# A change to a kernel

A Trainium2 kernel in raw Bass. Each change is traced through the code before it is run; then its result is given, and at the end why.

## The inputs

From the reference program:

~~~python
kernel_name = 'mk_seq_postln_d1_jaxref_r2_ef2616'
_drawn_inputs = setup_inputs
def setup_inputs(seed: int=0):
    np.random.seed(seed)
    _w = jnp.asarray
    def _L0_attn_setup():
        import jax, jax.numpy as jnp
        import numpy as np
        B, N, D = (4, 2048, 512)
        H, M = (16, 128)
        DH = D // H
        def _feature_map(t, omega):
            t_omega = jnp.einsum('bhnd,dm->bhnm', t, omega)
            norm_sq = 0.5 * jnp.sum(t * t, axis=-1, keepdims=True)
            return jnp.exp(t_omega - norm_sq)
        key = jax.random.key(seed)
        ks = jax.random.split(key, 6)
        x = jax.random.normal(ks[0], (B, N, D), dtype=jnp.float32)
        Wqkv = jax.random.normal(ks[1], (D, 3 * D), dtype=jnp.float32) * 0.02
        bqkv = jnp.zeros((3 * D,), dtype=jnp.float32)
        Wout = jax.random.normal(ks[2], (D, D), dtype=jnp.float32) * 0.02
        bout = jnp.zeros((D,), dtype=jnp.float32)
        omega = jax.random.normal(ks[3], (DH, M), dtype=jnp.float32)
        return {'x': x, 'Wqkv': Wqkv, 'bqkv': bqkv, 'Wout': Wout, 'bout': bout, 'omega': omega}
    _L0_attn_in = _L0_attn_setup()
    def _L0_ffn_setup():
        import jax, jax.numpy as jnp
        import numpy as np
        R = 64
        key = jax.random.key(seed)
        k1, k2, k3 = jax.random.split(key, 3)
        B, S, D_IN, D_OUT = (8, 2048, 512, 512)
        x = jax.random.normal(k1, (B, S, D_IN), dtype=jnp.float32)
        weight = jax.random.normal(k2, (D_OUT, D_IN), dtype=jnp.float32) * (1.0 / np.sqrt(D_IN))
        disha = jax.random.normal(k3, (R, D_OUT), dtype=jnp.float32) * 0.01
        return {'x': x, 'weight': weight, 'disha': disha}
    _L0_ffn_in = _L0_ffn_setup()
    _d = {'L0_attn_x': _L0_attn_in['x'], 'L0_attn_Wqkv': _L0_attn_in['Wqkv'], 'L0_attn_bqkv': _L0_attn_in['bqkv'], 'L0_attn_Wout': _L0_attn_in['Wout'], 'L0_attn_bout': _L0_attn_in['bout'], 'L0_attn_omega': _L0_attn_in['omega'], 'L0_ffn_weight': _L0_ffn_in['weight'], 'L0_ffn_disha': _L0_ffn_in['disha']}
    _x0 = _d['L0_attn_x']
    _d['L0_attn_x'] = jax.random.normal(jax.random.fold_in(jax.random.key(seed), 1), (8, 2048, 512), dtype=_x0.dtype)
    del _x0
    return _d
def setup_inputs(seed=0):
    import zlib
    import numpy as np
    out = dict(_drawn_inputs(seed))
    spreads = {'L0_attn_bqkv': (0.0, 0.1), 'L0_attn_bout': (0.0, 0.1)}
    factors = {}
    for name, (base, spread) in spreads.items():
        noise = np.random.default_rng([zlib.crc32(name.encode()), seed]).standard_normal(out[name].shape)
        drawn = base * np.exp(spread * noise) if base else spread * noise
        out[name] = jnp.asarray(drawn.astype(out[name].dtype))
    for name, factor in factors.items():
        out[name] = (out[name] * factor).astype(out[name].dtype)
    return out
~~~

## The kernel

This version passes the check below. Parts that the changes do not touch are left out, as marked.

~~~python
from contextlib import ExitStack
import concourse.bass as bass
from concourse import mybir
F32 = mybir.dt.float32
F16 = mybir.dt.float16
BF16 = mybir.dt.bfloat16
ALU = mybir.AluOpType
ACT = mybir.ActivationFunctionType
B, N, D = 8, 2048, 512
H, M = 16, 128
DH = D // H
P = 128
CHUNK = 512
CPB = N // CHUNK
TPC = CHUNK // P
KB = D // P
G = D // P
HPG = H // G
HALF = CHUNK // 2
W1 = DH + 1
WS = 16.0
NORM_MIN = -60000.0
STACK = 98
MOVES = 16 * (3 * HPG + 2 * G)
LN_EPS = 1e-5
DEN_EPS = 1e-6
ORDER = """
KP0. KF7' KP0 QN' KF8' KV6' Z0' FF1'. KV7' FF1' AT2' KF9' KV8' KP1. NM6' KP1 KF10' NM7' WO2'. KV9'
WO2' AT3' QF0 KF11' KP2. Y2' KV10' Z1' KP2 QP0. KF12' KV11' QF1 QP0 WO3'. KV12' QF2 KF13' WO3' YT2'
KP3. KF14' QF3 KP3 KV13' QF4 KF15' QP1. KV14' Y3' QF5 KN QF6 QP1 FF2'. QF7 KV15' FF2' KFIN' VP0.
YT3' Z2' VP0 NM0 FF3'. FF3' NM1 VP1. AT0 NM2 VP1 QF8 Z3' KF0 NM3 QP2. QP2 KF1 WO0. KV0 QF9 WO0 KF2
VP2. AT1 KV1 QF10 Y0 VP2 KF3 QF11 WO1. QF12 YT0 KV2 QF13 WO1 QF14 QP3. KF4 QF15 XS QP3 KV3 Y1 VP3.
VP3 KV4 FF0. KF5 NM4 FF0 YT1 KV5 KF6 NM5
"""
ORDER_FIRST = """
KP0. KF7' KP0 KV6' KF8' KP1. KFIN' KV7' KF9' KP1 KV8' KF10' KV9' KP2. KF11' KP2 KF12' KV10' KP3.
KV11' KF13' KP3 KV12' KF14' KV13' KF15' KV14' QP0. QP0 KN VP0. QP1. QP1 VP0 QP2. KV15' QP2 VP1. VP1
VP2. QP3. XS QP3 VP2 KF0 KF1 VP3. KV0 KF2 VP3 KV1 KV2 KF3 KF4 KV3 KF5 KF6 KV4 KV5
"""
ORDER_LAST = """
# ... lines 41 to 46 left out
def pieces(text):
    out = []
    for word in text.split():
        kind = word.rstrip(".'0123456789")
        index = int(word[len(kind):].rstrip(".'") or 0)
        halved = kind in ("KP", "VP", "QP", "WO", "FF")
        out.append((kind, index, "first" if word.endswith(".") else "last" if halved else "all",
                    int("'" in word)))
    return out
def later(order, kinds):
    keyed = [(n + kinds.get(p[0], 0) + (0.5 if p[0] in kinds else 0), p) for n, p in enumerate(order)]
    return [p for _, p in sorted(keyed, key=lambda x: x[0])]
PE_ORDERS = [pieces(text) for text in (ORDER_FIRST, ORDER, ORDER_LAST)]
ENDED = [[p for p in order if p[2] != "first"] for order in PE_ORDERS]
DVE_LAGS = {"AT": 1, "FF": 1, "KF": 1, "KP": 1, "QF": 1, "QN": 2, "QP": 1, "VP": 1, "WO": 2, "YT": 2, "Z": 1}
DVE_ORDERS = [later(order, DVE_LAGS) for order in ENDED]
SP_ORDERS = 3 * [pieces("""
XT NRQ' ST0' ST1' STK LX1 LX0 NRK ST2' ST3' LX3 LX2 STQ
""")]
A_KINDS = ("KP", "VP", "KN", "KF", "KV", "KFIN", "XS", "XT", "STK", "NRK")
Q_KINDS = ("QP", "QN", "STQ", "NRQ")
def build(nc, xt, x, wqkv, bqk, bv, wout, bout, omega, wffn, disha, out):
    ctx = ExitStack()
    with ctx:
        def sb(name, shape, dt):
            return ctx.enter_context(nc.sbuf_tensor(name, shape, dt))
        def ps(name):
            return ctx.enter_context(nc.psum_tensor(name, [P, 512], F32))
        def sem(name):
            return ctx.enter_context(nc.semaphore(name))
        wqkv_hi, wqkv_lo = (sb(f"wqkv_{s}", [P, KB, 3 * D], F16) for s in ("hi", "lo"))
        wout_hi, wout_lo = (sb(f"wout_{s}", [P, KB, D], F16) for s in ("hi", "lo"))
        wffn_hi, wffn_lo = (sb(f"wffn_{s}", [P, KB, D], F16) for s in ("hi", "lo"))
        xt_f = sb("xt_f", [P, KB, CHUNK], F32)
        xt_hi, xt_lo = (sb(f"xt_{s}", [P, CPB, KB, CHUNK], F16) for s in ("hi", "lo"))
        t_hi = {s: sb(f"t_hi_{s}", [P, G, CHUNK], F16) for s in "kq"}
        t_lo = {s: sb(f"t_lo_{s}", [P, G, CHUNK], F16) for s in "kq"}
        half_norm = sb("half_norm", [P, 2, CHUNK], F16)
        stack = {s: sb(f"stack_{s}", [P, HPG, G, CHUNK], F16) for s in "kq"}
        squares = {s: sb(f"squares_{s}", [P, G, CHUNK], F32) for s in "kq"}
        k_feat = sb("k_feat", [P, 2, 512], F32)
        k_feat_lo = sb("k_feat_lo", [P, 2, 512], BF16)
        v_hi = sb("v_hi", [P, TPC, H, W1], F16)
        v_lo = sb("v_lo", [P, TPC, H, DH], F16)
        kv_hi = sb("kv_hi", [P, H, W1], BF16)
        kv_lo = sb("kv_lo", [P, H, W1], BF16)
        q_feat = sb("q_feat", [P, H, HALF], F32)
        q_feat_lo = sb("q_feat_lo", [P, H, HALF], BF16)
        den = sb("den", [P, 2, 8], F32)
        attn = sb("attn", [P, D], F32)
        at_hi, at_lo = (sb(f"at_{s}", [P, KB, P], F16) for s in ("hi", "lo"))
        yt_hi, yt_lo = (sb(f"yt_{s}", [P, 2, KB, P], F16) for s in ("hi", "lo"))
        rows = sb("rows", [P, TPC, D], F32)
        stats = sb("stats", [P, 2, 6], F32)
        mean_var = sb("mean_var", [P, 2, 2, 2], F32)
# ... lines 102 to 104 left out
        bias_qk16 = sb("bias_qk16", [P, 2 * G], F32)
        bias_v16 = sb("bias_v16", [P, D], F32)
        bias_out = sb("bias_out", [P, D], F32)
        omega_f = sb("omega_f", [P, M], F32)
        omega_s = sb("omega_s", [P, M], F16)
        norm_w = sb("norm_w", [P, 32], F32)
        ident = sb("ident", [P, P], F32)
        w_stage = q_feat[:, :, :].rearrange("p h n -> p (h n)").rearrange("p (s n) -> p s n", s=2)
        w_place = [w_stage[:, 0, 0:3 * D], w_stage[:, 1, 0:3 * D]] + \
            [squares[s][:, :, :].rearrange("p g n -> p (g n)")[:, 0:3 * D] for s in "kq"] + \
            [w_stage[:, 0, :], w_stage[:, 1, :]]
        kv_f = squares["k"][:, :, :].rearrange("p g n -> p (g n)")[:, 0:H * W1].rearrange(
            "p (h w) -> p h w", w=W1)
        k_feat_hi = k_feat[:, :, :].bitcast(BF16)[:, :, 1::2]
        q_feat_hi = q_feat[:, :, :].bitcast(BF16)[:, :, 1::2]
        kv_ps = [ps("kv_ps0"), ps("kv_ps1")]
        bank_a, bank_kf = ps("bank_a"), ps("bank_kf")
        bank_qf, bank_nm = ps("bank_qf"), ps("bank_nm")
        bank_x, bank_y = ps("bank_x"), ps("bank_y")
        def bank_of(b, kind, i):
            if kind in ("KP", "VP", "KN"):
                return bank_y if isinstance(b, int) and b == 0 and kind != "KN" and i % 2 else bank_a
            return bank_y if kind in ("WO", "FF") else bank_x
        def heads(bank):
            return bank[:, 0:8 * W1].rearrange("p (h w) -> p h w", w=W1)
        SETUP_JOBS = KB + 2
        names = """const_loaded w_hi w_ready pool_const dve_const setup kp_done vp_done kn_done kf_done kv_done
            k_hi k_sq k_lo v_hi_done v_lo_done kn_hi kn_lo k_exp kfl kfin fin_a fin_b fin_c k_stacked
            qp_done qn_done qf_done nm_done at_done wo_done yt_done ff_done q_hi q_sq q_lo qn_hi qn_lo
            q_exp qfl q_stacked den_done rec_done normed at_hi_done at_lo_done yt_hi_done yt_lo_done
            xb_done r1_done st1 ag1 var1 rstd1 y_done r2_done st2 ag2 var2 rstd2 z_done
            xt_loaded xt_hi_done xt_lo_done dve_waited sp_waited""".split()
        S = {n: sem(n) for n in names}
        w_loaded = [sem(f"w_loaded{n}") for n in range(SETUP_JOBS)]
        x_loaded = [sem(f"x_loaded{t}") for t in range(TPC)]
        stored = [sem(f"stored{t}") for t in range(TPC)]
        def wait(eng, name, value):
            if not isinstance(value, int) or value > 0:
                eng.wait_ge(S[name] if isinstance(name, str) else name, value)
        def chunk_of(b, c, kind, back=0):
            first = 0 if kind in A_KINDS else CPB - 1 if kind in Q_KINDS else CPB
            return CPB * b + c - back - first
        def runs(b, c, kind, back=0):
            return not isinstance(b, int) or 0 <= chunk_of(b, c, kind, back) < B * CPB
        def order_at(b):
            return 1 if not isinstance(b, int) else 0 if b <= 0 else 2 if b >= B else 1
        def slots(eng, orders, step):
            def slot(b, c):
                for kind, i, what, back in orders[order_at(b)]:
                    if runs(b, c, kind, back) and (kind != "KFIN" or (c - back) % CPB == CPB - 1):
                        step(b, c - back, kind, i, what)
            def iteration(b):
                for c in range(CPB):
                    slot(b, c)
            iteration(0)
            iteration(1)
            with eng.Fori(2, B) as b:
                iteration(b)
            iteration(B)
            slot(B, CPB)
        block = ctx.enter_context(nc.Block())
        @block.sync
        def _(sp):
            def load_xt(k):
                sp.dma_start(xt_f[:, :, :], xt[k, :, :, :]).then_inc(S["xt_loaded"], 16)
# ... lines 170 to 184 left out
            def carry():
                sp.sem_inc(S["sp_waited"], 1)
            def load_x(b, c, t, n):
                tile = TPC * n + t
                wait(sp, stored[t], 16 * n)
                carry()
                sp.dma_start(rows[:, t, :], x[tile if isinstance(b, int) else sp.snap(tile), :, :]
                             ).then_inc(x_loaded[t], 16)
            def store(b, c, t, n):
                tile = TPC * n + t
                wait(sp, "z_done", tile + 1)
                carry()
                sp.dma_start(out[tile if isinstance(b, int) else sp.snap(tile), :, :], rows[:, t, :]
                             ).then_inc(stored[t], 16)
            def stack_up(s, n, name):
                wait(sp, f"{s}_lo", G * (n + 1))
                carry()
                wait(sp, f"{s}f_done", 16 * n)
                for j in range(HPG):
                    for row, t in enumerate((t_hi[s], t_lo[s], t_hi[s])):
                        sp.dma_start(stack[s][DH * row:DH * (row + 1), j, :, :],
                                     t[DH * j:DH * (j + 1), :, :]).then_inc(S[name], 16)
            def stack_norms(s, n, name):
                wait(sp, f"{s}n_lo", n + 1)
                for g in range(G):
                    for r in range(2):
                        sp.dma_start(stack[s][96 + r:97 + r, :, g, :],
                                     half_norm[32 * g:32 * g + HPG, r, :]).then_inc(S[name], 16)
            def step(b, c, kind, i, what):
                kA, j, jq = 4 * b + c, 4 * b - 4 + c, 4 * b - 3 + c
                if kind == "XT":
                    n = (kA + 1) % (B * CPB)
                    n = n if isinstance(b, int) else sp.snap(n)
                    wait(sp, "xt_lo_done", kA + 1)
                    carry()
                    load_xt(n)
                elif kind == "STK":
                    stack_up("k", kA, "k_stacked")
                elif kind == "NRK":
                    stack_norms("k", kA, "k_stacked")
                elif kind == "STQ":
                    stack_up("q", jq, "q_stacked")
                elif kind == "NRQ":
                    stack_norms("q", jq, "q_stacked")
                elif kind == "LX":
                    load_x(b, c, i, j)
                elif kind == "ST":
                    store(b, c, i, j)
            slots(sp, SP_ORDERS, step)
            for t in range(TPC):
                sp.wait_ge(stored[t], 16 * B * CPB)
            sp.wait_ge(S["xt_loaded"], 16 * (B * CPB + 1))
        @block.tensor
        def _(pe):
            pe.wait_ge(S["setup"], 1)
            pe.wait_ge(S["pool_const"], 2)
            FREED = {"KP": ("k_lo", 4), "VP": ("v_lo_done", 4), "KN": ("kn_lo", 1), "QP": ("q_lo", 4),
                     "QN": ("qn_lo", 1), "AT": ("at_lo_done", 4), "YT": ("yt_lo_done", 4),
                     "WO": ("r1_done", 4), "FF": ("r2_done", 4)}
            def bank_free(b, c, kind, i):
                bank = bank_of(b, kind, i)
                order = ENDED[order_at(b)]
                at = next(n for n, p in enumerate(order) if p[:2] == (kind, i))
                there, order = c + order[at][3], order[:at]
                while not isinstance(b, int) and there > -CPB or isinstance(b, int) and CPB * b + there >= 0:
                    for k, n, _, back in reversed(order):
                        where = b + there // CPB if isinstance(b, int) else b
                        if k in FREED and bank_of(where, k, n) is bank and runs(b, there, k, back):
                            name, per = FREED[k]
                            wait(pe, name, per * chunk_of(b, there, k, back) + n + 1)
                            return
                    there -= 1
                    order = ENDED[order_at(b + there // CPB if isinstance(b, int) else b)]
            def twelve(bank, parts, what, done):
                at = [(kb, s, m) for kb in range(KB) for s, m in (("hi", "hi"), ("lo", "hi"), ("hi", "lo"))]
                for n in (range(0, 6) if what == "first" else range(6, 12)):
                    lhs, rhs = parts(*at[n])
                    last = nc.tensor.matmul(bank[:, :], lhs, rhs, start=n == 0, stop=n == 11)
                if what == "last":
                    last.then_inc(S[done], 1)
            w3, xt_p = {"hi": wqkv_hi, "lo": wqkv_lo}, {"hi": xt_hi, "lo": xt_lo}
            at_p, wo_p = {"hi": at_hi, "lo": at_lo}, {"hi": wout_hi, "lo": wout_lo}
            yt_p, wf_p = [{"hi": yt_hi[:, u, :, :], "lo": yt_lo[:, u, :, :]} for u in range(2)], {"hi": wffn_hi, "lo": wffn_lo}
            def norms(done):
                for g in range(G):
                    last = nc.tensor.matmul(bank_x[32 * g:32 * (g + 1), :] if done == "qn_done" else
                                            bank_a[32 * g:32 * (g + 1), :],
                                            norm_w[:, :], squares[done[0]][:, g, :], start=True, stop=True,
                                            skip_group_check=True)
                last.then_inc(S[done], 1)
            def step(b, c, kind, i, what):
                kA, j, jq = 4 * b + c, 4 * b - 4 + c, 4 * b - 3 + c
                if kind == "KP":
                    if what == "first":
                        if i == 0:
                            wait(pe, "xt_lo_done", kA + 1)
                        bank_free(b, c, kind, i)
                    twelve(bank_of(b, kind, i), lambda kb, s, m: (w3[s][:, kb, D + P * i:D + P * (i + 1)],
# ... lines 283 to 288 left out
                elif kind == "KN":
                    wait(pe, "k_sq", G * (kA + 1))
                    bank_free(b, c, kind, i)
                    norms("kn_done")
# ... lines 293 to 335 left out
                elif kind == "QF":
# ... lines 337 to 340 left out
                    for e in range(2):
                        hh = 2 * pair + e
                        last = nc.tensor.matmul(bank_qf[:, HALF * e:HALF * (e + 1)], omega_s[0:STACK, :],
                                                stack["q"][0:STACK, hh // G, hh % G,
                                                           HALF * half:HALF * (half + 1)],
                                                start=True, stop=True)
                    last.then_inc(S["qf_done"], 1)
                elif kind == "NM":
                    t, u = i // 2, i % 2
                    wait(pe, "qfl", 16 * j + 8 * (t // 2 + 1))
                    if i == 0:
                        wait(pe, "kfin", b)
                    wait(pe, "normed", 8 * j + i)
                    for hl in range(8):
                        h = 8 * u + hl
# ... lines 356 to 360 left out
                        last = nc.tensor.matmul(o, q_feat_lo[:, hh, pos], kv_hi[:, h, :], start=False,
                                                stop=True)
                    last.then_inc(S["nm_done"], 1)
                elif kind in ("AT", "YT"):
                    if kind == "AT":
                        wait(pe, "normed", 8 * j + 2 * i + 2)
                    else:
                        wait(pe, "y_done", TPC * j + i + 1)
                    bank_free(b, c, kind, i)
                    src = attn[:, :] if kind == "AT" else rows[:, i, :]
                    for kb in range(KB):
                        last = nc.tensor.transpose(bank_x[:, P * kb:P * (kb + 1)],
                                                   src[:, P * kb:P * (kb + 1)], ident[:, :])
                    last.then_inc(S["at_done" if kind == "AT" else "yt_done"], 1)
                elif kind in ("WO", "FF"):
                    if what == "first":
                        wait(pe, "at_lo_done" if kind == "WO" else "yt_lo_done", TPC * j + i + 1)
                        bank_free(b, c, kind, i)
                    l, r = (at_p, wo_p) if kind == "WO" else (yt_p[i % 2], wf_p)
                    twelve(bank_y, lambda kb, s, m: (l[s][:, kb, :], r[m][:, kb, :]), what,
                           "wo_done" if kind == "WO" else "ff_done")
            slots(pe, PE_ORDERS, step)
        @block.scalar
        def _(act):
            act.wait_ge(S["setup"], 1)
            def project(s, bank, n, i, first_bias):
                wait(act, f"{s}p_done", G * n + i + 1)
                if i == 0:
                    wait(act, f"{s}_stacked", MOVES * n)
                m = first_bias + i
                nc.scalar.activation(t_hi[s][:, i, :], bank[:, :], ACT.Identity,
                                     bias=bias_qk16[:, m:m + 1]).then_inc(S[f"{s}_hi"], 1)
            def square(s, bank, i, first_bias):
                m = first_bias + i
                nc.scalar.activation(squares[s][:, i, :], bank[:, :], ACT.Square,
                                     bias=bias_qk[:, m:m + 1], scale=1.0 / WS).then_inc(S[f"{s}_sq"], 1)
            def step(b, c, kind, i, what):
                kA, j, jq = 4 * b + c, 4 * b - 4 + c, 4 * b - 3 + c
                if kind == "KP":
                    project("k", bank_of(b, kind, i), kA, i, G)
                    if i == 0:
                        wait(act, "kn_done", kA)
                        if c == 1:
                            wait(act, "kfin", b)
                    square("k", bank_of(b, kind, i), i, G)
                elif kind == "QP":
                    project("q", bank_x, jq, i, 0)
                    if i == 0:
                        wait(act, "qn_done", jq)
                    square("q", bank_x, i, 0)
                elif kind == "VP":
                    wait(act, "vp_done", TPC * kA + i + 1)
                    if i == 0:
                        wait(act, "kv_done", 16 * kA)
                    nc.scalar.activation(v_hi[:, i, :, 0:DH],
                                         bank_of(b, kind, i)[:, :].rearrange("p (h d) -> p h d", d=DH),
                                         ACT.Copy).then_inc(S["v_hi_done"], 1)
                elif kind == "KF":
                    wait(act, "kf_done", 16 * kA + i + 1)
                    wait(act, "kv_done", 16 * kA + i - 1)
                    nc.scalar.activation(k_feat[:, i % 2, :], bank_kf[:, :], ACT.Exp,
                                         scale=1.0 / WS).then_inc(S["k_exp"], 1)
                elif kind == "QF":
                    wait(act, "qf_done", 16 * j + i + 1)
                    if isinstance(b, int) and j == 0 and i == 0:
                        wait(act, "w_ready", SETUP_JOBS)
                    if i % 8 == 0:
                        wait(act, "nm_done", 8 * j + i // 2)
                    pair = i % 8
                    nc.scalar.activation(q_feat[:, 2 * pair:2 * pair + 2, :],
                                         bank_qf[:, :].rearrange("p (e n) -> p e n", e=2), ACT.Exp,
                                         scale=1.0 / WS).then_inc(S["q_exp"], 1)
                elif kind == "AT":
                    wait(act, "at_done", TPC * j + i + 1)
                    wait(act, "wo_done", TPC * j + i)
                    nc.scalar.activation(at_hi[:, :, :], bank_x[:, :].rearrange("p (k n) -> p k n", k=KB),
                                         ACT.Copy).then_inc(S["at_hi_done"], 1)
                elif kind == "YT":
                    wait(act, "yt_done", TPC * j + i + 1)
                    wait(act, "ff_done", TPC * j + i - 1)
                    nc.scalar.activation(yt_hi[:, i % 2, :, :], bank_x[:, :].rearrange("p (k n) -> p k n", k=KB),
                                         ACT.Copy).then_inc(S["yt_hi_done"], 1)
            slots(act, ENDED, step)
        @block.vector
        def _(dve):
            v = nc.vector
            v.memset(norm_w[:, :], 0.0).then_inc(S["dve_const"], 1)
            v.memset(minus_half[:, :], -0.5).then_inc(S["dve_const"], 1)
            v.memset(v_hi[:, :, :, DH:W1], 1.0).then_inc(S["dve_const"], 1)
            v.memset(omega_s[96:98, :], WS).then_inc(S["dve_const"], 1)
            dve.wait_ge(S["dve_const"], 4)
            for j in range(HPG):
                v.memset(norm_w[DH * j:DH * (j + 1), j:j + 1], -0.5).then_inc(S["dve_const"], 1)
            def split_x(slot, k):
                wait(dve, "xt_loaded", 16 * (k + 1))
                v.tensor_copy(xt_hi[:, slot, :, :], xt_f[:, :, :]).then_inc(S["xt_hi_done"], 1)
            def split_w(n, hi, lo):
                v.tensor_scalar(hi, w_place[n], WS, None, ALU.mult).then_inc(S["w_hi"], 1)
                dve.wait_ge(S["w_hi"], n + 1)
                v.scalar_tensor_tensor(out=lo, in0=w_place[n], scalar=WS, in1=hi, op0=ALU.mult,
                                       op1=ALU.subtract).then_inc(S["w_ready"], 1)
            for n in range(KB):
                dve.wait_ge(w_loaded[n], 16)
# ... lines 464 to 467 left out
            v.tensor_copy(omega_s[0:96, :], omega_f[0:96, :]).then_inc(S["dve_const"], 1)
            v.tensor_scalar(bias_qk16[:, :], bias_qk[:, :], WS, None, ALU.mult).then_inc(S["dve_const"], 1)
            v.tensor_scalar(bias_v16[:, :], bias_v16[:, :], WS, None, ALU.mult).then_inc(S["dve_const"], 1)
# ... lines 471 to 481 left out
                        v.tensor_tensor(at, at, attn[:, :], ALU.add).then_inc(S["dve_const"], 1)
                    dve.wait_ge(S["dve_const"], 12 + KB)
                split_w(n, *(w[:, :, :].rearrange("p k n -> p (k n)") for w in (hi, lo)))
            def stats_of(src, ln, u, before, value, s_name, a_name, v_name, n):
                dve.wait_ge(before, value)
                v.bn_stats(stats[:, ln, :], src).then_inc(S[s_name], 1)
                dve.wait_ge(S[s_name], n)
                dve.sem_inc(S["dve_waited"], 1)
                v.bn_aggr(mean_var[:, ln, u, :], stats[:, ln, :]).then_inc(S[a_name], 1)
                dve.wait_ge(S[a_name], n)
                v.tensor_scalar(mean_var[:, ln, u, 1:2], mean_var[:, ln, u, 1:2], LN_EPS, None,
                                ALU.add).then_inc(S[v_name], 1)
            def t_low(s, bank, n, i, first_bias):
                wait(dve, f"{s}_sq", G * n + i + 1)
                if i == 0:
                    wait(dve, f"{s}_stacked", MOVES * n)
                m = first_bias + i
                v.scalar_tensor_tensor(out=t_lo[s][:, i, :], in0=bank[:, :], scalar=bias_qk16[:, m:m + 1],
                                       in1=t_hi[s][:, i, :], op0=ALU.add,
                                       op1=ALU.subtract).then_inc(S[f"{s}_lo"], 1)
            def norm_parts(s, bank, n, k_moved, q_moved):
                wait(dve, f"{s}n_done", n + 1)
                wait(dve, "k_stacked", MOVES * k_moved)
                wait(dve, "q_stacked", MOVES * q_moved)
                v.tensor_scalar(half_norm[:, 0, :], bank[:, :], NORM_MIN, None,
                                ALU.max).then_inc(S[f"{s}n_hi"], 1)
                wait(dve, f"{s}n_hi", n + 1)
                v.scalar_tensor_tensor(out=half_norm[:, 1, :], in0=bank[:, :], scalar=NORM_MIN,
                                       in1=half_norm[:, 0, :], op0=ALU.max,
                                       op1=ALU.subtract).then_inc(S[f"{s}n_lo"], 1)
            def step(b, c, kind, i, what):
# ... lines 513 to 523 left out
                elif kind == "VP":
# ... lines 525 to 527 left out
                    v.tensor_tensor(v_lo[:, i, :, :],
                                    bank_of(b, kind, i)[:, :].rearrange("p (h d) -> p h d", d=DH),
                                    v_hi[:, i, :, 0:DH], ALU.subtract).then_inc(S["v_lo_done"], 1)
                elif kind == "KF":
                    wait(dve, "k_exp", 16 * kA + i + 1)
                    wait(dve, "kv_done", 16 * kA + i - 1)
                    v.tensor_tensor(k_feat_lo[:, u, :], k_feat[:, u, :], k_feat_hi[:, u, :],
                                    ALU.subtract).then_inc(S["kfl"], 1)
                elif kind == "QF":
                    wait(dve, "q_exp", 16 * j + i + 1)
                    if i % 8 == 0:
                        wait(dve, "nm_done", 8 * j + i // 2)
                    at = slice(2 * (i % 8), 2 * (i % 8) + 2)
                    v.tensor_tensor(q_feat_lo[:, at, :], q_feat[:, at, :], q_feat_hi[:, at, :],
                                    ALU.subtract).then_inc(S["qfl"], 1)
                elif kind == "KFIN":
                    wait(dve, "kv_done", 16 * (kA + 1))
                    wait(dve, "nm_done", 8 * (j + 1))
                    wait(dve, "kn_done", kA + 2 if runs(b, c + 1, "KN") else kA + 1)
                    for uu in range(2):
                        src = heads(kv_ps[uu])
                        dst = kv_f[:, 8 * uu:8 * uu + 8, :]
                        v.tensor_tensor(dst[:, :, 0:DH],
                                        bias_v16[:, 256 * uu:256 * (uu + 1)].rearrange("p (h d) -> p h d", d=DH),
                                        src[:, :, DH:W1].to_broadcast([P, 8, DH]),
                                        ALU.mult).then_inc(S["fin_a"], 1)
                        v.tensor_copy(dst[:, :, DH:W1], src[:, :, DH:W1]).then_inc(S["fin_a"], 1)
                    done = b + c // CPB
                    wait(dve, "fin_a", 4 * done + 4)
                    for uu in range(2):
                        dst = kv_f[:, 8 * uu:8 * uu + 8, 0:DH]
                        v.tensor_tensor(dst, heads(kv_ps[uu])[:, :, 0:DH], dst, ALU.add).then_inc(S["fin_b"], 1)
                    wait(dve, "fin_b", 2 * done + 2)
                    v.tensor_copy(kv_hi[:, :, :], kv_f[:, :, :]).then_inc(S["fin_c"], 1)
                    wait(dve, "fin_c", done + 1)
                    v.tensor_tensor(kv_lo[:, :, :], kv_f[:, :, :], kv_hi[:, :, :],
                                    ALU.subtract).then_inc(S["kfin"], 1)
                elif kind == "NM":
                    t, uu = i // 2, i % 2
                    m = 8 * j + i + 1
                    wait(dve, "nm_done", m)
                    src = heads(bank_nm)
                    v.tensor_scalar(den[:, 0, :], src[:, :, DH:W1].rearrange("p h o -> p (h o)"), DEN_EPS,
                                    None, ALU.add).then_inc(S["den_done"], 1)
                    wait(dve, "den_done", m)
                    v.reciprocal(den[:, 1, :], den[:, 0, :]).then_inc(S["rec_done"], 1)
                    wait(dve, "rec_done", m)
                    if uu == 0:
                        wait(dve, "at_done", TPC * j + t)
                    v.tensor_tensor(attn[:, 256 * uu:256 * (uu + 1)].rearrange("p (h d) -> p h d", d=DH),
                                    src[:, :, 0:DH],
                                    den[:, 1, :].rearrange("p (h o) -> p h o", o=1).to_broadcast([P, 8, DH]),
                                    ALU.mult).then_inc(S["normed"], 1)
                elif kind == "AT":
                    wait(dve, "at_hi_done", n)
                    v.tensor_tensor(at_lo[:, :, :], bank_x[:, :].rearrange("p (k n) -> p k n", k=KB),
                                    at_hi[:, :, :], ALU.subtract).then_inc(S["at_lo_done"], 1)
                elif kind == "YT":
                    wait(dve, "yt_hi_done", n)
                    v.tensor_tensor(yt_lo[:, u, :, :], bank_x[:, :].rearrange("p (k n) -> p k n", k=KB),
                                    yt_hi[:, u, :, :], ALU.subtract).then_inc(S["yt_lo_done"], 1)
                elif kind == "WO":
                    wait(dve, "wo_done", n)
                    wait(dve, "xb_done", n)
                    v.scalar_tensor_tensor(out=rows[:, i, :], in0=bank_y[:, :], scalar=1.0 / WS / WS,
                                           in1=rows[:, i, :], op0=ALU.mult,
                                           op1=ALU.add).then_inc(S["r1_done"], 1)
                    stats_of(rows[:, i, :], 0, u, S["r1_done"], n, "st1", "ag1", "var1", n)
                elif kind == "Y":
                    wait(dve, "rstd1", n)
                    v.tensor_scalar(rows[:, i, :], rows[:, i, :], mean_var[:, 0, u, 0:1], rstd[:, 0, u:u + 1],
                                    ALU.subtract, ALU.mult).then_inc(S["y_done"], 1)
                elif kind == "FF":
                    wait(dve, "ff_done", n)
                    v.scalar_tensor_tensor(out=rows[:, i, :], in0=bank_y[:, :], scalar=1.0 / WS,
                                           in1=rows[:, i, :], op0=ALU.mult,
                                           op1=ALU.add).then_inc(S["r2_done"], 1)
                    stats_of(rows[:, i, :], 1, u, S["r2_done"], n, "st2", "ag2", "var2", n)
                elif kind == "Z":
                    wait(dve, "rstd2", n)
                    v.tensor_scalar(rows[:, i, :], rows[:, i, :], mean_var[:, 1, u, 0:1], rstd[:, 1, u:u + 1],
                                    ALU.subtract, ALU.mult).then_inc(S["z_done"], 1)
                elif kind == "XS":
                    wait(dve, "qp_done", G * (kA - 2))
                    split_x((c + 1) % CPB, kA + 1)
            slots(dve, DVE_ORDERS, step)
        @block.gpsimd
        def _(pool):
            nc.gpsimd.memset(ident[:, :], 0.0).then_inc(S["pool_const"], 1)
            pool.wait_ge(S["pool_const"], 1)
            nc.gpsimd.affine_select(out=ident[:, :], in_=ident[:, :], compare_op=ALU.not_equal, fill=1.0,
                                    base=0, pattern=[[-1, P]], channel_multiplier=1
                                    ).then_inc(S["pool_const"], 1)
            pool.wait_ge(S["dve_const"], 4)
            pool.wait_ge(S["const_loaded"], 16 * 8)
            def split_x_low(slot, k):
                wait(pool, "xt_hi_done", k + 1)
                for kb in range(KB):
                    last = nc.gpsimd.tensor_tensor(xt_lo[:, slot, kb, :], xt_f[:, kb, :],
                                                   xt_hi[:, slot, kb, :], ALU.subtract)
                last.then_inc(S["xt_lo_done"], 1)
            def add_bias(j, t):
                wait(pool, x_loaded[t], 16 * (j + 1))
                nc.gpsimd.tensor_tensor(rows[:, t, :], rows[:, t, :], bias_out[:, :],
                                        ALU.add).then_inc(S["xb_done"], 1)
            split_x_low(0, 0)
            BIAS_BEHIND = (("NM", 0), ("NM", 2), ("QF", 12), ("NM", 4))
            def step(b, c, kind, i, what):
                kA, j = 4 * b + c, 4 * b - 4 + c
                if kind in ("WO", "FF"):
                    ln = 0 if kind == "WO" else 1
                    wait(pool, f"var{ln + 1}", TPC * j + i + 1)
                    nc.gpsimd.tensor_tensor(rstd[:, ln, i % 2:i % 2 + 1], mean_var[:, ln, i % 2, 1:2],
                                            minus_half[:, :], ALU.pow).then_inc(S[f"rstd{ln + 1}"], 1)
                elif (kind, i) in BIAS_BEHIND:
                    add_bias(j, BIAS_BEHIND.index((kind, i)))
                elif kind == "XS":
                    split_x_low((c + 1) % CPB, kA + 1)
            slots(pool, ENDED, step)
_OUT_SHAPE = (B, N, D)
def kernel(**inputs):
# ... lines 649 to 667 left out
    args = [nc.dram_tensor(n, a.shape, mybir.dt.from_np(a.dtype), kind="ExternalInput").ap()
            for n, a in arrays.items()]
    out = nc.dram_tensor("out", (n_tiles, P, D), F32, kind="ExternalOutput").ap()
# ... lines 671 to 674 left out
~~~

## The check

Each version is built for the chip and then run in the instruction-level simulator with its race detector on. The run must end, and the outputs must be finite and agree with the reference within bounds. A version can fail by a data race, a semaphore race, a deadlock, NaN or inf, wrong values, a read of memory that it has not written, or a refusal by the build. The simulator fills memory that was never written with NaN and refuses most reads of bytes that still belong to an earlier tile.

## Change 1, to the kernel above

~~~diff
--- before.py
+++ after.py
@@ -25,16 +25,16 @@
 LN_EPS = 1e-5
 DEN_EPS = 1e-6
 ORDER = """
-KP0. KF7' KP0 QN' KF8' KV6' Z0' FF1'. KV7' FF1' AT2' KF9' KV8' KP1. NM6' KP1 KF10' NM7' WO2'. KV9'
-WO2' AT3' QF0 KF11' KP2. Y2' KV10' Z1' KP2 QP0. KF12' KV11' QF1 QP0 WO3'. KV12' QF2 KF13' WO3' YT2'
-KP3. KF14' QF3 KP3 KV13' QF4 KF15' QP1. KV14' Y3' QF5 KN QF6 QP1 FF2'. QF7 KV15' FF2' KFIN' VP0.
+QN' KP0. KF7' KP0 KF8' KV6' Z0' FF1'. KV7' FF1' AT2' KF9' KV8' KP1. NM6' KP1 KF10' NM7' WO2'. KV9'
+WO2' AT3' QF0 KF11' KP2. Y2' KV10' Z1' KP2 KP3. KF12' KV11' QF1 KP3 WO3'. KV12' QF2 KF13' WO3' YT2'
+KN QP0. KF14' QF3 QP0 KV13' QF4 KF15' QP1. KV14' Y3' QF5 QF6 QP1 FF2'. QF7 KV15' FF2' KFIN' VP0.
 YT3' Z2' VP0 NM0 FF3'. FF3' NM1 VP1. AT0 NM2 VP1 QF8 Z3' KF0 NM3 QP2. QP2 KF1 WO0. KV0 QF9 WO0 KF2
 VP2. AT1 KV1 QF10 Y0 VP2 KF3 QF11 WO1. QF12 YT0 KV2 QF13 WO1 QF14 QP3. KF4 QF15 XS QP3 KV3 Y1 VP3.
 VP3 KV4 FF0. KF5 NM4 FF0 YT1 KV5 KF6 NM5
 """
 ORDER_FIRST = """
 KP0. KF7' KP0 KV6' KF8' KP1. KFIN' KV7' KF9' KP1 KV8' KF10' KV9' KP2. KF11' KP2 KF12' KV10' KP3.
-KV11' KF13' KP3 KV12' KF14' KV13' KF15' KV14' QP0. QP0 KN VP0. QP1. QP1 VP0 QP2. KV15' QP2 VP1. VP1
+KV11' KF13' KP3 KV12' KF14' KV13' KF15' KV14' KN QP0. QP0 VP0. QP1. QP1 VP0 QP2. KV15' QP2 VP1. VP1
 VP2. QP3. XS QP3 VP2 KF0 KF1 VP3. KV0 KF2 VP3 KV1 KV2 KF3 KF4 KV3 KF5 KF6 KV4 KV5
 """
 ORDER_LAST = """
@@ -61,7 +61,7 @@
 DVE_LAGS = {"AT": 1, "FF": 1, "KF": 1, "KP": 1, "QF": 1, "QN": 2, "QP": 1, "VP": 1, "WO": 2, "YT": 2, "Z": 1}
 DVE_ORDERS = [later(order, DVE_LAGS) for order in ENDED]
 SP_ORDERS = 3 * [pieces("""
-XT NRQ' ST0' ST1' STK LX1 LX0 NRK ST2' ST3' LX3 LX2 STQ
+XT NRQ' ST0' TA2' TA3' ST1' TY2' STK LX1 LX0 NRK TY3' ST2' TA0 ST3' LX3 LX2 TA1 TY0 STQ TY1
 """)]
 A_KINDS = ("KP", "VP", "KN", "KF", "KV", "KFIN", "XS", "XT", "STK", "NRK")
 Q_KINDS = ("QP", "QN", "STQ", "NRQ")
@@ -83,19 +83,20 @@
         t_lo = {s: sb(f"t_lo_{s}", [P, G, CHUNK], F16) for s in "kq"}
         half_norm = sb("half_norm", [P, 2, CHUNK], F16)
         stack = {s: sb(f"stack_{s}", [P, HPG, G, CHUNK], F16) for s in "kq"}
-        squares = {s: sb(f"squares_{s}", [P, G, CHUNK], F32) for s in "kq"}
+        squares = sb("squares", [P, G, CHUNK], F32)
         k_feat = sb("k_feat", [P, 2, 512], F32)
         k_feat_lo = sb("k_feat_lo", [P, 2, 512], BF16)
         v_hi = sb("v_hi", [P, TPC, H, W1], F16)
         v_lo = sb("v_lo", [P, TPC, H, DH], F16)
+        kv_f = sb("kv_f", [P, H, W1], F32)
         kv_hi = sb("kv_hi", [P, H, W1], BF16)
         kv_lo = sb("kv_lo", [P, H, W1], BF16)
         q_feat = sb("q_feat", [P, H, HALF], F32)
         q_feat_lo = sb("q_feat_lo", [P, H, HALF], BF16)
         den = sb("den", [P, 2, 8], F32)
         attn = sb("attn", [P, D], F32)
-        at_hi, at_lo = (sb(f"at_{s}", [P, KB, P], F16) for s in ("hi", "lo"))
-        yt_hi, yt_lo = (sb(f"yt_{s}", [P, 2, KB, P], F16) for s in ("hi", "lo"))
+        at_row, y_row = (sb(n, [P, 2, D], F16) for n in ("at_row", "y_row"))
+        at_t, yt_t = (sb(n, [P, 2, 2 * KB, P], F16) for n in ("at_t", "yt_t"))
         rows = sb("rows", [P, TPC, D], F32)
         stats = sb("stats", [P, 2, 6], F32)
         mean_var = sb("mean_var", [P, 2, 2, 2], F32)
@@ -105,16 +106,13 @@
         bias_qk16 = sb("bias_qk16", [P, 2 * G], F32)
         bias_v16 = sb("bias_v16", [P, D], F32)
         bias_out = sb("bias_out", [P, D], F32)
-        omega_f = sb("omega_f", [P, M], F32)
         omega_s = sb("omega_s", [P, M], F16)
         norm_w = sb("norm_w", [P, 32], F32)
-        ident = sb("ident", [P, P], F32)
+        omega_f = k_feat[:, 0, 0:M]
         w_stage = q_feat[:, :, :].rearrange("p h n -> p (h n)").rearrange("p (s n) -> p s n", s=2)
         w_place = [w_stage[:, 0, 0:3 * D], w_stage[:, 1, 0:3 * D]] + \
-            [squares[s][:, :, :].rearrange("p g n -> p (g n)")[:, 0:3 * D] for s in "kq"] + \
+            [t[:, :, :].rearrange("p g n -> p (g n)")[:, 0:3 * D] for t in (squares, rows)] + \
             [w_stage[:, 0, :], w_stage[:, 1, :]]
-        kv_f = squares["k"][:, :, :].rearrange("p g n -> p (g n)")[:, 0:H * W1].rearrange(
-            "p (h w) -> p h w", w=W1)
         k_feat_hi = k_feat[:, :, :].bitcast(BF16)[:, :, 1::2]
         q_feat_hi = q_feat[:, :, :].bitcast(BF16)[:, :, 1::2]
         kv_ps = [ps("kv_ps0"), ps("kv_ps1")]
@@ -128,15 +126,16 @@
         def heads(bank):
             return bank[:, 0:8 * W1].rearrange("p (h w) -> p h w", w=W1)
         SETUP_JOBS = KB + 2
-        names = """const_loaded w_hi w_ready pool_const dve_const setup kp_done vp_done kn_done kf_done kv_done
+        names = """const_loaded w_hi w_ready dve_const setup kp_done vp_done kn_done kf_done kv_done
             k_hi k_sq k_lo v_hi_done v_lo_done kn_hi kn_lo k_exp kfl kfin fin_a fin_b fin_c k_stacked
-            qp_done qn_done qf_done nm_done at_done wo_done yt_done ff_done q_hi q_sq q_lo qn_hi qn_lo
-            q_exp qfl q_stacked den_done rec_done normed at_hi_done at_lo_done yt_hi_done yt_lo_done
+            qp_done qn_done qf_done nm_done wo_done ff_done q_hi q_sq q_lo qn_hi qn_lo
+            q_exp qfl q_stacked den_done rec_done normed at_hi_done at_lo_done y_hi_done y_lo_done
             xb_done r1_done st1 ag1 var1 rstd1 y_done r2_done st2 ag2 var2 rstd2 z_done
             xt_loaded xt_hi_done xt_lo_done dve_waited sp_waited""".split()
         S = {n: sem(n) for n in names}
         w_loaded = [sem(f"w_loaded{n}") for n in range(SETUP_JOBS)]
         x_loaded = [sem(f"x_loaded{t}") for t in range(TPC)]
+        at_moved, y_moved = ([sem(f"{k}_moved{u}") for u in range(2)] for k in ("at", "y"))
         stored = [sem(f"stored{t}") for t in range(TPC)]
         def wait(eng, name, value):
             if not isinstance(value, int) or value > 0:
@@ -210,9 +209,20 @@
                     for r in range(2):
                         sp.dma_start(stack[s][96 + r:97 + r, :, g, :],
                                      half_norm[32 * g:32 * g + HPG, r, :]).then_inc(S[name], 16)
+            def turn(source, made, freed, target, moved, n, i):
+                wait(sp, made, n)
+                carry()
+                wait(sp, freed, n - 2)
+                carry()
+                sp.dma_start_transpose(target[:, i % 2, :, :], source[:, :, :].rearrange("p s n -> p (s n)")
+                                       ).then_inc(moved[i % 2], 16)
             def step(b, c, kind, i, what):
                 kA, j, jq = 4 * b + c, 4 * b - 4 + c, 4 * b - 3 + c
-                if kind == "XT":
+                if kind == "TA":
+                    turn(at_row, "at_lo_done", "wo_done", at_t, at_moved, TPC * j + i + 1, i)
+                elif kind == "TY":
+                    turn(y_row, "y_lo_done", "ff_done", yt_t, y_moved, TPC * j + i + 1, i)
+                elif kind == "XT":
                     n = (kA + 1) % (B * CPB)
                     n = n if isinstance(b, int) else sp.snap(n)
                     wait(sp, "xt_lo_done", kA + 1)
@@ -237,10 +247,9 @@
         @block.tensor
         def _(pe):
             pe.wait_ge(S["setup"], 1)
-            pe.wait_ge(S["pool_const"], 2)
+            pe.wait_ge(S["dve_const"], 12)
             FREED = {"KP": ("k_lo", 4), "VP": ("v_lo_done", 4), "KN": ("kn_lo", 1), "QP": ("q_lo", 4),
-                     "QN": ("qn_lo", 1), "AT": ("at_lo_done", 4), "YT": ("yt_lo_done", 4),
-                     "WO": ("r1_done", 4), "FF": ("r2_done", 4)}
+                     "QN": ("qn_lo", 1), "WO": ("r1_done", 4), "FF": ("r2_done", 4)}
             def bank_free(b, c, kind, i):
                 bank = bank_of(b, kind, i)
                 order = ENDED[order_at(b)]
@@ -263,13 +272,14 @@
                 if what == "last":
                     last.then_inc(S[done], 1)
             w3, xt_p = {"hi": wqkv_hi, "lo": wqkv_lo}, {"hi": xt_hi, "lo": xt_lo}
-            at_p, wo_p = {"hi": at_hi, "lo": at_lo}, {"hi": wout_hi, "lo": wout_lo}
-            yt_p, wf_p = [{"hi": yt_hi[:, u, :, :], "lo": yt_lo[:, u, :, :]} for u in range(2)], {"hi": wffn_hi, "lo": wffn_lo}
+            wo_p, wf_p = {"hi": wout_hi, "lo": wout_lo}, {"hi": wffn_hi, "lo": wffn_lo}
+            def halves(turned, i):
+                return {"hi": turned[:, i % 2, 0:KB, :], "lo": turned[:, i % 2, KB:2 * KB, :]}
             def norms(done):
                 for g in range(G):
                     last = nc.tensor.matmul(bank_x[32 * g:32 * (g + 1), :] if done == "qn_done" else
                                             bank_a[32 * g:32 * (g + 1), :],
-                                            norm_w[:, :], squares[done[0]][:, g, :], start=True, stop=True,
+                                            norm_w[:, :], squares[:, g, :], start=True, stop=True,
                                             skip_group_check=True)
                 last.then_inc(S[done], 1)
             def step(b, c, kind, i, what):
@@ -361,22 +371,11 @@
                         last = nc.tensor.matmul(o, q_feat_lo[:, hh, pos], kv_hi[:, h, :], start=False,
                                                 stop=True)
                     last.then_inc(S["nm_done"], 1)
-                elif kind in ("AT", "YT"):
-                    if kind == "AT":
-                        wait(pe, "normed", 8 * j + 2 * i + 2)
-                    else:
-                        wait(pe, "y_done", TPC * j + i + 1)
-                    bank_free(b, c, kind, i)
-                    src = attn[:, :] if kind == "AT" else rows[:, i, :]
-                    for kb in range(KB):
-                        last = nc.tensor.transpose(bank_x[:, P * kb:P * (kb + 1)],
-                                                   src[:, P * kb:P * (kb + 1)], ident[:, :])
-                    last.then_inc(S["at_done" if kind == "AT" else "yt_done"], 1)
                 elif kind in ("WO", "FF"):
                     if what == "first":
-                        wait(pe, "at_lo_done" if kind == "WO" else "yt_lo_done", TPC * j + i + 1)
+                        wait(pe, (at_moved if kind == "WO" else y_moved)[i % 2], 16 * (2 * j + i // 2 + 1))
                         bank_free(b, c, kind, i)
-                    l, r = (at_p, wo_p) if kind == "WO" else (yt_p[i % 2], wf_p)
+                    l, r = (halves(at_t, i), wo_p) if kind == "WO" else (halves(yt_t, i), wf_p)
                     twelve(bank_y, lambda kb, s, m: (l[s][:, kb, :], r[m][:, kb, :]), what,
                            "wo_done" if kind == "WO" else "ff_done")
             slots(pe, PE_ORDERS, step)
@@ -392,21 +391,19 @@
                                      bias=bias_qk16[:, m:m + 1]).then_inc(S[f"{s}_hi"], 1)
             def square(s, bank, i, first_bias):
                 m = first_bias + i
-                nc.scalar.activation(squares[s][:, i, :], bank[:, :], ACT.Square,
+                nc.scalar.activation(squares[:, i, :], bank[:, :], ACT.Square,
                                      bias=bias_qk[:, m:m + 1], scale=1.0 / WS).then_inc(S[f"{s}_sq"], 1)
             def step(b, c, kind, i, what):
                 kA, j, jq = 4 * b + c, 4 * b - 4 + c, 4 * b - 3 + c
                 if kind == "KP":
                     project("k", bank_of(b, kind, i), kA, i, G)
                     if i == 0:
-                        wait(act, "kn_done", kA)
-                        if c == 1:
-                            wait(act, "kfin", b)
+                        wait(act, "qn_done", jq)
                     square("k", bank_of(b, kind, i), i, G)
                 elif kind == "QP":
                     project("q", bank_x, jq, i, 0)
                     if i == 0:
-                        wait(act, "qn_done", jq)
+                        wait(act, "kn_done", min(kA + 1, B * CPB) if isinstance(b, int) else kA + 1)
                     square("q", bank_x, i, 0)
                 elif kind == "VP":
                     wait(act, "vp_done", TPC * kA + i + 1)
@@ -431,15 +428,13 @@
                                          bank_qf[:, :].rearrange("p (e n) -> p e n", e=2), ACT.Exp,
                                          scale=1.0 / WS).then_inc(S["q_exp"], 1)
                 elif kind == "AT":
-                    wait(act, "at_done", TPC * j + i + 1)
-                    wait(act, "wo_done", TPC * j + i)
-                    nc.scalar.activation(at_hi[:, :, :], bank_x[:, :].rearrange("p (k n) -> p k n", k=KB),
-                                         ACT.Copy).then_inc(S["at_hi_done"], 1)
+                    wait(act, "normed", 8 * j + 2 * i + 2)
+                    wait(act, at_moved[(i - 1) % 2], 16 * (2 * j + (i - 1) // 2 + 1))
+                    nc.scalar.activation(at_row[:, 0, :], attn[:, :], ACT.Copy).then_inc(S["at_hi_done"], 1)
                 elif kind == "YT":
-                    wait(act, "yt_done", TPC * j + i + 1)
-                    wait(act, "ff_done", TPC * j + i - 1)
-                    nc.scalar.activation(yt_hi[:, i % 2, :, :], bank_x[:, :].rearrange("p (k n) -> p k n", k=KB),
-                                         ACT.Copy).then_inc(S["yt_hi_done"], 1)
+                    wait(act, "y_done", TPC * j + i + 1)
+                    wait(act, y_moved[(i - 1) % 2], 16 * (2 * j + (i - 1) // 2 + 1))
+                    nc.scalar.activation(y_row[:, 0, :], rows[:, i, :], ACT.Copy).then_inc(S["y_hi_done"], 1)
             slots(act, ENDED, step)
         @block.vector
         def _(dve):
@@ -543,7 +538,6 @@
                 elif kind == "KFIN":
                     wait(dve, "kv_done", 16 * (kA + 1))
                     wait(dve, "nm_done", 8 * (j + 1))
-                    wait(dve, "kn_done", kA + 2 if runs(b, c + 1, "KN") else kA + 1)
                     for uu in range(2):
                         src = heads(kv_ps[uu])
                         dst = kv_f[:, 8 * uu:8 * uu + 8, :]
@@ -573,19 +567,19 @@
                     v.reciprocal(den[:, 1, :], den[:, 0, :]).then_inc(S["rec_done"], 1)
                     wait(dve, "rec_done", m)
                     if uu == 0:
-                        wait(dve, "at_done", TPC * j + t)
+                        wait(dve, "at_lo_done", TPC * j + t)
                     v.tensor_tensor(attn[:, 256 * uu:256 * (uu + 1)].rearrange("p (h d) -> p h d", d=DH),
                                     src[:, :, 0:DH],
                                     den[:, 1, :].rearrange("p (h o) -> p h o", o=1).to_broadcast([P, 8, DH]),
                                     ALU.mult).then_inc(S["normed"], 1)
                 elif kind == "AT":
                     wait(dve, "at_hi_done", n)
-                    v.tensor_tensor(at_lo[:, :, :], bank_x[:, :].rearrange("p (k n) -> p k n", k=KB),
-                                    at_hi[:, :, :], ALU.subtract).then_inc(S["at_lo_done"], 1)
+                    v.tensor_tensor(at_row[:, 1, :], attn[:, :], at_row[:, 0, :],
+                                    ALU.subtract).then_inc(S["at_lo_done"], 1)
                 elif kind == "YT":
-                    wait(dve, "yt_hi_done", n)
-                    v.tensor_tensor(yt_lo[:, u, :, :], bank_x[:, :].rearrange("p (k n) -> p k n", k=KB),
-                                    yt_hi[:, u, :, :], ALU.subtract).then_inc(S["yt_lo_done"], 1)
+                    wait(dve, "y_hi_done", n)
+                    v.tensor_tensor(y_row[:, 1, :], rows[:, i, :], y_row[:, 0, :],
+                                    ALU.subtract).then_inc(S["y_lo_done"], 1)
                 elif kind == "WO":
                     wait(dve, "wo_done", n)
                     wait(dve, "xb_done", n)
@@ -613,11 +607,6 @@
             slots(dve, DVE_ORDERS, step)
         @block.gpsimd
         def _(pool):
-            nc.gpsimd.memset(ident[:, :], 0.0).then_inc(S["pool_const"], 1)
-            pool.wait_ge(S["pool_const"], 1)
-            nc.gpsimd.affine_select(out=ident[:, :], in_=ident[:, :], compare_op=ALU.not_equal, fill=1.0,
-                                    base=0, pattern=[[-1, P]], channel_multiplier=1
-                                    ).then_inc(S["pool_const"], 1)
             pool.wait_ge(S["dve_const"], 4)
             pool.wait_ge(S["const_loaded"], 16 * 8)
             def split_x_low(slot, k):
~~~

### Trace

1. Hunks in order.
- `ORDER`, `ORDER_FIRST`: `QN'` moves to the head of a slot, `KN` ahead of `QP0`, and KP3 and QP0 swap.
- `SP_ORDERS`: gains TA0-3 and TY0-3.
- Buffers: one `squares`; own `kv_f`; `at_row`, `y_row` [P,2,D] F16; `at_t`, `yt_t` [P,2,8,P] F16; `ident` goes; `omega_f` becomes a view of `k_feat`; `w_place[3]` becomes `rows`.
- Semaphores: `pool_const`, `at_done`, `yt_done` go; `y_hi_done`/`y_lo_done` are renamed; `at_moved[2]`, `y_moved[2]` are new.
- SP: `turn`, a transposing DMA.
- PE: waits for `dve_const` 12; `FREED` loses AT/YT; the PE transposes go; WO/FF wait for `*_moved`.
- ACT: new waits before the squares; AT/YT copy rows to fp16.
- DVE: the `kn_done` wait in KFIN goes; AT/YT subtract in SBUF.
- Pool: the identity goes.

2. Space per partition. Removed: 8192 (one squares) + 512 + 512 + 2048 (at) + 4096 (yt) = 15360. Added: 2112 + 4096 (two row buffers) + 8192 (two turned buffers) = 14400. The footprint shrinks. Semaphores grow by one, to 63 + 6 + 4 + 4 + 4 = 81.

3. Can KP squares overwrite `squares` while QN still reads it? ACT at KP0: `wait(act, "qn_done", jq)`. In slot (b=2,c=0) jq is 5, and the `QN'` of that slot has chunk 4 and brings `qn_done` to 5. `QN'` stands first in the PE order, so the wait can be met. At (1,0) jq=1, and `QN'` runs chunk 0. Closed in the steady state.

4. In b=0 slots 0 to 3 jq is negative or 0, so that wait vanishes. Is KN of chunk 0 ordered before the squares of chunk 1? In `ORDER_FIRST`, `KN` precedes `VP0.`. KN is the previous user of bank_a, so `bank_free` makes PE wait for `kn_lo` 1 before VP0, and DVE's norm parts wait for `kn_done` first. The later KP0 of slot 1 increments `kp_done`, which ACT waits for in `project`. The chain is explicit.

5. QP squares: `wait(act, "kn_done", min(kA + 1, B * CPB) ...)`. At (0,3) the value is 4, and `KN QP0.` gives the fourth KN first. At b=8 the value stays 32, already reached. There no KP separates QN of chunk 29 from QP squares of chunk 30. Is that pair ordered? bank_x now holds only QP and QN, so QP0's `bank_free` waits for `qn_lo` of the latest QN, if `QN'` comes before QP0 in `ORDER_LAST`. That text is left out and unchanged. The old ACT wait `qn_done >= jq` at QP0, with bank_x shared by QN and QP0, could only have ended with `QN'` first. The pair is ordered through DVE.

6. KFIN without its `kn_done` wait: the wait guarded the alias of `kv_f` on `squares["k"]`, which is gone. All of `kv_f` is written before it is read (`fin_a` covers 0:DH and DH:W1). The next KFIN waits for `nm_done`, whose NM0 waited for `kfin`.

7. `rows` as weight staging: DVE reads it in a setup split, and SP's first LX writes it at (1,0). Before that SP ran STK of b=0, waiting for `k_lo`, followed by `carry()`. `k_lo` comes from DVE after its setup, and from `k_sq` after ACT's `setup` wait. The loads of the staging are left out; the shape 3*D = 1536 fits in 2048 elements.

8. `omega_f` in `k_feat`: DVE copies it to `omega_s` under `dve_const`. The printed counts are 4 + 4 + 3 = 11 with further ones left out; a later DVE wait of 12 + KB shows that at least 12 is reached in setup. PE waits for 12, KF follows, and ACT writes `k_feat` only after `kf_done`. The overwrite is ordered.

9. `turn` legality: 2-byte dtype, 128 partitions, SBUF destination, issued from SP. These meet what the Trainium skill's DMA page asks of dtype, partitions, destination and issuing engine, and the page warns of two transposing streams; here only SP transposes, so one stream exists. The source is [128, 1024] (hi then lo) and the target [128, 8, 128]; blocks 0-3 are hi and 4-7 lo, as `halves` reads them. The exact output layout rests on the builder, but the shapes agree.

10. Row-buffer reuse. ACT AT for i waits `at_moved[(i - 1) % 2]` at `16 * (2 * j + (i - 1) // 2 + 1)`. For j=0: i=0 gives 0, i=1 gives parity 0 at 16, i=2 parity 1 at 16, i=3 parity 0 at 32. For j=1, i=0: parity 1 at 32, which TA3 of j=0 supplies. DVE's low half follows `at_hi_done`. YT counts alike. Two DMAs on one parity: `wait(sp, freed, n - 2)` waits for WO i-2, which itself waited for the full count of that semaphore, so no two of them are in flight on one semaphore. The same line frees `at_t`. Both waits are carried before the DMA.

11. `attn`: NM with uu=0 waits `at_lo_done` TPC*j+t. DVE AT waited for `at_hi_done`, so ACT's read is finished too. FF's write to `rows` follows `ff_done`, hence `y_moved`, hence both reads.

12. Deadlock in the steady slot, following SP. TA2' needs AT2, i.e. NM5 of the slot before and TA1; ST0' before it needs Z0. DVE AT2 (9.5) lies behind FF1' (8.5), which PE runs after TY1 of the previous slot. PE WO2 waits for TA2'. AT3 needs NM7 (14 on DVE), with NM6 (11) after AT2. TA3' precedes ST1', whose Z1' sits at 23.5; WO3 follows. TY2' needs Y2' and precedes STK; STK needs KP3 (28.5) and KF15'. PE's KN needs `k_lo` of KP3, while DVE's KN is at 33 and asks for nothing later. TY3' comes after NRK, and FF3' on PE after KN and KF15'. TA0 follows ST2' and precedes ST3'; WO0 comes after FF3'. TY0 and TY1 follow Y0 and Y1; FF0 needs only TY0. No cycle appears.

13. First and last trips: TA/TY use the default lag of `chunk_of`, starting at b=1,c=0 for unprimed pieces, with primed ones skipped there. Slot (8,4) runs primed pieces for chunk 31. `ORDER_LAST` is left out, so its order against the new SP list is not fully checkable; the list keeps tile order for TA and TY.

14. Weighing: no race, count or cycle was found. The riskiest new access is the overwrite of the shared `squares`, closed by `wait(act, "qn_done", jq)` and the `kn_done` wait, and in the edge trips by `bank_free`. What remains is the transpose layout and the unseen last order. The forecast is a pass.

Verdict before the run: it passes the check (chance of passing: 82 in 100).

### Result

The version deadlocked.

~~~text
DeadlockException: Deadlock detected!
simulate(): machine quiescent with 56 timeline(s) still parked — deadlock:
  core 0 I-12479: parked on SemWait { wait: SyncWait { sync_type: semaphore, id: 127, ant_name: Some("nm_done"), wait_mode: sem_ge_imm, wait_value: Some(4), wait_reg: None }, receive_overhead_ns: 8 }
  core 0 I-14753: parked on SemWait { wait: SyncWait { sync_type: semaphore, id: 142, ant_name: Some("at_lo_done"), wait_mode: sem_ge_imm, wait_value: Some(1), wait_reg: None }, receive_overhead_ns: 7 }
  core 0 I-18332: parked on SemWait { wait: SyncWait { sync_type: semaphore, id: 149, ant_name: Some("var1"), wait_mode: sem_ge_imm, wait_value: Some(1), wait_reg: None }, receive_overhead_ns: 35 }
[cut]
~~~

## Trying a fix

The printed part of the cut message has waits for `nm_done` 4, `at_lo_done` 1 and `var1` 1. The middle one is DVE at NM2, with j=0: `wait(dve, "at_lo_done", TPC*j + t)` asks for 1. That count comes from DVE's own AT0. In `ORDER`, AT0 stands directly before NM2, but `"AT": 1` gives it the key n+1.5 against n+1, so DVE reaches NM2 first. ACT's QF8 then lacks the fourth `nm_done`, and Pool lacks `var1` for WO0. The changed NM wait set this off; `at_done` came from PE. The wait is needed, as both halves read `attn`. A repair can put DVE's AT before NM2. A lag of 0 does so and leaves it behind NM1; the printed AT1 to AT3 already precede their next NM writes.

~~~diff
--- before.py
+++ after.py
@@ -59,5 +59,5 @@
 PE_ORDERS = [pieces(text) for text in (ORDER_FIRST, ORDER, ORDER_LAST)]
 ENDED = [[p for p in order if p[2] != "first"] for order in PE_ORDERS]
-DVE_LAGS = {"AT": 1, "FF": 1, "KF": 1, "KP": 1, "QF": 1, "QN": 2, "QP": 1, "VP": 1, "WO": 2, "YT": 2, "Z": 1}
+DVE_LAGS = {"AT": 0, "FF": 1, "KF": 1, "KP": 1, "QF": 1, "QN": 2, "QP": 1, "VP": 1, "WO": 2, "YT": 2, "Z": 1}
 DVE_ORDERS = [later(order, DVE_LAGS) for order in ENDED]
 SP_ORDERS = 3 * [pieces("""
~~~

With key n+0.5, AT0 falls between NM1 and NM2, so `normed` 2 lets ACT copy, DVE subtracts, and NM2's wait is met. AT3 now also precedes WO2 on DVE; it needs TA2, which needs only WO0, so no cycle arises. No space or count changes. The left-out `ORDER_LAST` could still place NM2 before AT0, and the transpose or the shared `squares` may hide a second fault; a pass is more likely than not. Chance of passing: 72 in 100.

The patched version passed the check.

The run confirms that the deadlock is gone in the simulator; it was not run on a chip. The patch cures the fault. It gives up DVE's one-place delay of AT1 to AT3 too, though in the printed `ORDER` only AT0 stood too late; placing NM2 behind `VP1` in `ORDER` would also put AT0 first there, but it was not run and leaves `ORDER_LAST`, which is not printed, as it is. The forecast's "which needs only WO0" is false: TA2 also waits for `at_lo_done`, through `wait(sp, made, n)`.

## Why change 1 failed

A wait on a count that only the waiting engine raises can be met only if the raising step stands earlier in that engine's own order; the Trainium skill's statement that VectorE's queue is strict FIFO is the rule. Before the change `at_done` came from PE, so DVE's late AT did no harm. A chip would therefore hang too (not run).

The trace in hindsight. Step 11 quoted the deciding wait, "NM with uu=0 waits `at_lo_done` TPC*j+t", and used it only to show that `attn` is safe. It named DVE's AT as the step behind that count, but did not ask where AT stands against NM in DVE's own order.

Step 12 then applied the lags to one pair of AT and NM, AT2' at 9.5 and NM6', which stands at 11, a pair that does close, and passed over AT0 and NM2, at 56.5 and 56. In the patched version AT0 stands at 55.5. The step ended "No cycle appears" after following mainly SP.

Of step 14's "no race, count or cycle was found", the word on the cycle falls with step 12. The sums in step 2 recount correctly.

To carry over. When a change replaces a wait on another engine's semaphore with one that the waiting engine raises itself, compute both places in that engine's own issue order, lags included, for every index.
